# A change to a kernel

A Trainium2 kernel in Tile. Each change is traced through the code before it is run; then its result is given, and at the end why.

## The inputs

From the reference program:

~~~python
kernel_name = 'mk_gnn_ffn_d1_gnn_r8_7ced3d'
~~~

The reference program's inputs, by name, type and shape:

~~~text
x: float32 [12500, 256]
src: int32 [200000]
dst: int32 [200000]
L0_gnn_W1: float32 [256, 256]
L0_gnn_b1: float32 [256]
L0_gnn_W2: float32 [256, 256]
L0_gnn_b2: float32 [256]
L0_gnn_W3: float32 [256, 256]
L0_gnn_b3: float32 [256]
L0_ffn_attention_mask: float32 [8, 1, 1, 512]
L0_ffn_wr: float32 [256, 1]
L0_ffn_br: float32 [1]
L0_ffn_w1: float32 [256, 1024]
L0_ffn_b1: float32 [1024]
L0_ffn_w2: float32 [1024, 256]
L0_ffn_b2: float32 [256]
~~~

## The kernel

This version passes the check below. Parts that the changes do not touch are left out, as marked.

~~~python
import math
from contextlib import ExitStack
import concourse.bass as bass
import concourse.tile as tile
from concourse import mybir
from concourse._compat import with_exitstack
from concourse.bass import ds
F32 = mybir.dt.float32
BF16 = mybir.dt.bfloat16
I32 = mybir.dt.int32
AF = mybir.ActivationFunctionType
OP = mybir.AluOpType
AX = mybir.AxisListType
DVE = mybir.EngineType.DVE
P = 128
N = 12500
D = 256
E = 200000
H = 4 * D
NB = (N + P - 1) // P
TAIL = N - (NB - 1) * P
GT = 4
GE = GT * P
NT = (E + P - 1) // P
NG = (NT + GT - 1) // GT
TC = (NT + P - 1) // P
UG = (E + NB * (GE - 1)) // GE
UT = UG * GT
# ... lines 29 to 40 left out
WB = 4
NP = 4
HOT = NP * WB
PASSES = (3, NP, 2)
# ... lines 45 to 53 left out
    return int((E * p - 5 * math.sqrt(E * p * (1 - p))) // GE)
def groups_done(blocks):
    p = math.sqrt(min(blocks * P / N, 1.0))
    return min(NG, -int(-(E * p + 5 * math.sqrt(E * p * (1 - p))) // GE))
def pairs(b0):
    b = b0
    while b < NB:
        n = 1 if b + 2 >= NB and TAIL < P else min(2, NB - b)
# ... lines 62 to 68 stand in the diff
    ctx: ExitStack,
    tc: tile.TileContext,
    x: bass.AP,
    src: bass.AP,
    dst: bass.AP,
    gw1: bass.AP,
    gb1: bass.AP,
    gw2: bass.AP,
    gb2: bass.AP,
    gw3: bass.AP,
    gb3: bass.AP,
    wr: bass.AP,
    br: bass.AP,
    w1: bass.AP,
    b1: bass.AP,
    w2: bass.AP,
    b2: bass.AP,
    out: bass.AP,
):
    nc = tc.nc
    DC = D // P
    HK = H // P
    const = ctx.enter_context(tc.tile_pool(name="const", bufs=1))
    small = ctx.enter_context(tc.tile_pool(name="small", bufs=2))
    dram = ctx.enter_context(tc.tile_pool(name="dram", bufs=1, space=bass.MemoryType.DRAM))
    slots = dram.tile([P * UT, 2], I32, name="slots")
    counts = [dram.tile([NS, P, 2 * WB, HB * U], BF16, name=f"counts{p}") for p in range(NP)]
    owns = [dram.tile([NB * P, D], F32, name=f"own{i}") for i in range(3)]
    ys = dram.tile([NB * P, 2, D], F32, name="ys")
    tables = [dram.tile([NB * P, PARTS * D], BF16, name=f"table{i}") for i in range(3)]
    def rows(v, n):
        return bass.AP(tensor=v.tensor, offset=v.offset, ap=[[0, P], [1, n]])
# ... lines 101 to 112 left out
    before = const.tile([P, P], F32, name="before")
    nc.vector.tensor_scalar(before, col_less, 0.0, None, op0=OP.is_gt)
# ... lines 115 to 123 left out
    graph = of_graph.enter_context(tc.tile_pool(name="graph", bufs=1))
# ... lines 125 to 128 left out
    block_at = graph.tile([1, UG], I32, name="block_at")
    ring_at = graph.tile([1, 2, NG], I32, name="ring_at")
    cnt = graph.tile([P, NB], F32, name="cnt")
    unruly = graph.tile([1, 1], I32, name="unruly")
    bad = const.tile([P, 9], F32, name="bad")
    nc.vector.memset(bad, 0.0)
# ... lines 135 to 143 left out
    nc.vector.tensor_scalar(by_parity[:, :, 1], iota[:, :NB], float(NB), None, op0=OP.add)
# ... lines 145 to 151 left out
    nc.vector.tensor_scalar(odd_at, odd, float(NB), None, op0=OP.mult)
    own_half = graph.tile([P, P], F32, name="own_half")
    nc.vector.tensor_scalar(own_half, iota, float(U), None, op0=OP.is_ge)
# ... lines 155 to 161 left out
    def layer_product(pool, i):
        wt = pool.tile([P, DC, D], F32, name="gw", bufs=1)
# ... lines 164 to 169 left out
    def groups():
        b = 0
        while b < NB:
            n = min(GB, NB - b)
            if b + n == NB and TAIL < P and n > 1:
                n -= 1
            yield b, n
            b += n
# ... lines 178 to 183 left out
    def load_x(to):
        if TAIL < P:
            nc.gpsimd.memset(to[:, NB - 1, :], 0.0)
        for b, n in groups():
            move_rows(nc.sync, x, to[:, b : b + n, :], b, n, False)
    def first_stats(work, of):
# ... lines 190 to 192 left out
        def squares(b, n):
            for j in range(b, b + n):
                dump = work.tile([P, D], F32, name="dump")
                nc.scalar.activation(
                    dump, of[:, j, :], AF.Square, bias=less[:, j : j + 1], accum_out=square[:, j : j + 1]
                )
        last = None
        for b, n in groups():
            for j in range(b, b + n):
                dump = work.tile([P, D], F32, name="dump")
                nc.scalar.activation(dump, of[:, j, :], AF.Identity, accum_out=total[:, j : j + 1])
            nc.scalar.mul(less[:, b : b + n], total[:, b : b + n], -1.0 / D)
            if last is not None:
# ... lines 206 to 213 left out
    def in_lanes(steps):
        lanes = []
        steps = iter(steps)
        while True:
            lanes = [lane for lane in lanes if next(lane, "end") != "end"]
            lane = next(steps, None)
            if lane is not None:
                next(lane)
                lanes.append(lane)
            elif not lanes:
                break
    of_first = ExitStack()
    first_pool = of_first.enter_context(tc.tile_pool(name="first", bufs=2))
# ... lines 227 to 235 left out
    with ExitStack() as s:
        edges = s.enter_context(tc.tile_pool(name="tiles", bufs=1))
        psum = s.enter_context(tc.tile_pool(name="ps_tiles", bufs=2, space=bass.MemoryType.PSUM))
        nc.gpsimd.memset(lo, -1.0)
        of = []
        full = TC * P if E == TC * P * P else (TC - 1) * P
        for k, (v, fill) in enumerate(((dst, -1), (src, 0))):
# ... lines 243 to 246 left out
            more = E // P - full
            if more:
                nc.sync.dma_start(
                    raw[:more, TC - 1, :], v[full * P : (full + more) * P].rearrange("(t e) -> t e", e=P)
                )
            if ER:
                nc.sync.dma_start(
                    raw[more : more + 1, TC - 1, :ER], v[E - ER : E].rearrange("(t e) -> t e", t=1)
# ... lines 255 to 257 left out
            of.append(rawf)
        with nc.allow_non_contiguous_dma(reason="one target of each group"):
            q = NG // (DT // GT)
            nc.sync.dma_start(
                first_of[:q, :],
                bass.AP(tensor=dst.tensor, offset=dst.offset, ap=[[DT * P, q], [GE, DT // GT]]),
            )
            r = NG - q * (DT // GT)
            if r:
                nc.sync.dma_start(
                    first_of[q : q + 1, :r],
                    bass.AP(tensor=dst.tensor, offset=dst.offset + q * DT * P, ap=[[DT * P, 1], [GE, r]]),
# ... lines 270 to 272 left out
        for k, to in ((0, dt), (1, idx)):
            for c in range(0, TC, 4):
                n = min(4, TC - c)
                pt = psum.tile([P, 4, P], F32, name="pt0")
                for j in range(n):
                    nc.tensor.transpose(pt[:, j, :], of[k][:, c + j, :], ident)
# ... lines 279 to 286 left out
        if ER:
            no = edges.tile([P, 1], F32, name="no")
            nc.vector.tensor_scalar(no, dt[:, NT - 1 : NT], 0.0, float(2 * P), op0=OP.min, op1=OP.mult)
            nc.vector.tensor_tensor(lo[:, NT - 1 : NT], li[:, NT - 1 : NT], no, OP.add)
        p0 = psum.tile([P, NG], F32, name="p0")
        nc.tensor.matmul(p0, ones[0:1, :], dt[0:1, 0 : NG * GT : GT], start=True, stop=True)
        g0 = edges.tile([P, NG], I32, name="g0")
        nc.vector.tensor_copy(g0, p0)
        r0 = edges.tile([P, NG], I32, name="r0")
        nc.vector.tensor_scalar(r0, g0, P - 1, None, op0=OP.bitwise_and)
        rf = edges.tile([P, NG], F32, name="rf")
        nc.vector.tensor_copy(rf, r0)
        nc.vector.tensor_scalar(here[:, :NG], rf, pcol, None, op0=OP.is_le)
        nc.vector.tensor_scalar(there[:, :NG], rf, pcol, None, op0=OP.is_gt)
        b0 = edges.tile([1, NG], I32, name="b0")
        nc.vector.tensor_scalar(b0, g0[0:1, :], 7, None, op0=OP.logical_shift_right)
        nc.vector.tensor_scalar(block_at[:, :NG], b0, float(NB - 1), float(D), op0=OP.min, op1=OP.mult)
        b1_ = edges.tile([1, NG], I32, name="b1_")
        nc.vector.tensor_scalar(b1_, b0, 1, None, op0=OP.add)
        for k, v in enumerate((b0, b1_)):
            slot_k = edges.tile([1, NG], I32, name=f"slot{k}")
            nc.vector.tensor_scalar(slot_k, v, R - 1, None, op0=OP.bitwise_and)
            nc.vector.tensor_scalar(ring_at[:, k, :], slot_k, float(D), None, op0=OP.mult)
        far = edges.tile([P, NG, GT], F32, name="far")
        nc.vector.tensor_tensor(
            far, dt[:, : NG * GT].rearrange("p (g t) -> p g t", t=GT),
            p0[:, :, None].to_broadcast([P, NG, GT]), OP.subtract,
        )
        farf = far.rearrange("p g t -> p (g t)")
        nc.vector.scalar_tensor_tensor(farf, farf, -float(P - 1), farf, op0=OP.add, op1=OP.mult)
        if NT < NG * GT:
# ... lines 318 to 320 left out
        nc.vector.tensor_reduce(bad[:, 0:1], farf, AX.X, OP.max)
        least = edges.tile([1, NG], F32, name="least")
        nc.gpsimd.memset(least, -1.0)
        ends = [b + n for b, n in pairs(min(PASSES) * WB)] + [h * WB for h in PASSES]
        for e in sorted(set(ends)):
            if groups_done(e) < NG:
                nc.gpsimd.memset(least[:, groups_done(e) : groups_done(e) + 1], float(e * P))
        nc.vector.tensor_tensor(least, p0[0:1, :], least, OP.is_lt)
        nc.vector.tensor_reduce(bad[0:1, 8:9], least, AX.X, OP.max)
        for k, h in enumerate(sorted(set(PASSES))):
            t = first_group(h * WB) * GT
            nc.vector.tensor_scalar(bad[:, 2 + k : 3 + k], dt[:, t - 1 : t], float(h * WB * P), None, op0=OP.is_ge)
    with ExitStack() as s:
        hot = s.enter_context(tc.tile_pool(name="hot0", bufs=3))
        edges = s.enter_context(tc.tile_pool(name="count", bufs=1))
        ps_c = s.enter_context(tc.tile_pool(name="ps_c", bufs=1, space=bass.MemoryType.PSUM))
# ... lines 337 to 351 left out
        nc.vector.tensor_reduce(
            per, pcnt.rearrange("p w (g t) -> p g w t", t=GT), AX.X, OP.add
# ... lines 354 to 363 left out
        ps_d = s.enter_context(tc.tile_pool(name="ps_d", bufs=1, space=bass.MemoryType.PSUM))
        pdeg = ps_d.tile([P, NB], F32, name="pdeg")
        for g in range(DT // GT):
            for k, op in ((0, OP.is_ge), (1, OP.is_lt)):
# ... lines 368 to 376 left out
    def sort_edges():
        with ExitStack() as s:
            edges = s.enter_context(tc.tile_pool(name="edges", bufs=1))
            hot = s.enter_context(tc.tile_pool(name="hot", bufs=2))
            work = s.enter_context(tc.tile_pool(name="work", bufs=2))
            slot = edges.tile([P, UT, 2], I32, name="slot")
# ... lines 383 to 404 left out
            if ER:
                sent = edges.tile([P, 1], F32, name="sent")
                nc.vector.tensor_scalar(sent, pcol, float(ER), float(2 * NB), op0=OP.is_ge, op1=OP.mult)
                nc.vector.tensor_tensor(hi[:, EC:NCOL], hi[:, EC:NCOL], sent, OP.add)
            nc.gpsimd.memset(slot[:, :, 0], 0)
            nc.gpsimd.memset(slot[:, :, 1], -1)
            nc.sync.dma_start(slots.rearrange("(p u) k -> p (u k)", p=P), slot.rearrange("p u k -> p (u k)"))
            def one_hot(of, c, n, width, name):
                t = hot.tile([P, HC if name != "rank" else RC, width], BF16, name=f"oh_{name}")
                nc.vector.tensor_tensor(
                    t[:, :n, :],
                    of[:, c : c + n, None].to_broadcast([P, n, width]),
# ... lines 417 to 421 left out
            with tc.tile_pool(name="ps_deg", bufs=1, space=bass.MemoryType.PSUM) as psum:
                pdeg = psum.tile([P, NB], F32, name="pdeg2")
# ... lines 424 to 430 left out
                pn = psum.tile([P, 1], F32, name="pn")
                nc.tensor.matmul(pn[:NB], cnt, ones[:, 0:1], start=True, stop=True)
                n_i = edges.tile([P, 1], I32, name="n_i")
                nc.vector.tensor_scalar(n_i[:NB], pn[:NB], float(GE - 1), None, op0=OP.add)
# ... lines 435 to 438 left out
                pb = psum.tile([1, NB], F32, name="pb")
                nc.tensor.matmul(pb, n_t[:NB], before[:NB, :NB], start=True, stop=True)
                nc.vector.tensor_scalar(base, pb, float(GE), None, op0=OP.mult)
                pe = psum.tile([P, 1], F32, name="pe")
# ... lines 443 to 448 left out
                pu = psum.tile([1, UG], F32, name="pu")
                nc.tensor.matmul(pu, ones[:NB, 0:1], past[:NB, :], start=True, stop=True)
                nc.vector.tensor_scalar(block_at, pu, float(NB - 1), float(D), op0=OP.min, op1=OP.mult)
            nc.vector.memset(here, 1.0)
            nc.vector.memset(there, 0.0)
            psum = s.enter_context(tc.tile_pool(name="ps_sort", bufs=2, space=bass.MemoryType.PSUM))
            def rank(c, n, base, pos):
                oh = one_hot(hi, c, n, NB, "rank")
                pr = psum.tile([P, RC + 1, NB], F32, name="pr")
# ... lines 458 to 467 left out
                nc.vector.tensor_reduce(pos, own[:, :n, :], AX.X, OP.add)
                return nxt
            scattered = []
            def scatter(c, n, pos):
# ... lines 472 to 476 left out
                nc.vector.scalar_tensor_tensor(
                    at[:, :n], pi[:, 1, :n], float(UT), pi[:, 2, :n], op0=OP.mult, op1=OP.add
                )
                for j in range(n):
                    m = ER if c + j == EC else P
                    st = nc.gpsimd.indirect_dma_start(
                        out=slots,
                        out_offset=bass.IndirectOffsetOnAxis(ap=at[:m, j : j + 1], axis=0),
# ... lines 485 to 487 left out
                    tc.declare_no_dep(st.ins, group="scatter", reason="each edge has a place of its own")
                    tc.add_to_no_dep_group("scatter", st.ins)
                    scattered.append(st.ins.name)
# ... lines 491 to 497 left out
            ld = nc.sync.dma_start(slot.rearrange("p u k -> p (u k)"), slots.rearrange("(p u) k -> p (u k)", p=P))
            landed = mybir.DependencyInfo(mybir.DependencyClass.Sync, mybir.DependencyReason.DATA)
            for name in scattered:
                tc.add_manual_dep(ld.ins, name, landed, reason="every edge is in its place")
            nc.vector.tensor_copy(idx, slot[:, :, 0])
            nc.vector.tensor_copy(lo, slot[:, :, 1])
    with tc.tile_pool(name="begin", bufs=1) as work, tc.tile_pool(
        name="ps_b", bufs=1, space=bass.MemoryType.PSUM
    ) as psum:
        pt = psum.tile([P, 1], F32, name="pt_b")
# ... lines 508 to 510 left out
        pa = psum.tile([P, HOT], F32, name="pa_b")
# ... lines 512 to 514 left out
        nc.vector.tensor_scalar(reach, pa, float(E - P * len(CHUNKS)), None, op0=OP.is_gt)
        nc.vector.tensor_reduce(bad[:, 4:5], reach, AX.X, OP.max)
        nc.vector.tensor_scalar(begin, pa, float(E - P * len(CHUNKS)), None, op0=OP.min)
        for c in range(1, len(CHUNKS)):
            nc.vector.tensor_scalar(more_at[:, c - 1 : c], begin[:, 0:1], float(c * P), None, op0=OP.add)
        cap = work.tile([P, HOT], F32, name="cap")
        nc.vector.memset(cap[:, 1:PAIRED], float(P))
        nc.vector.memset(cap[:, PAIRED:], float(U))
        have = work.tile([P, len(CHUNKS)], F32, name="have")
        for c, m in enumerate(CHUNKS):
            nc.vector.memset(have[:, c : c + 1], float(m))
        nc.vector.tensor_scalar(have, have, pcol, float(P), op0=OP.is_gt, op1=OP.mult)
        nc.vector.tensor_reduce(cap[:, 0:1], have, AX.X, OP.add)
        over = work.tile([P, HOT], F32, name="over")
        nc.vector.tensor_scalar(cap[:, 0:1], cap[:, 0:1], -1.0, None, op0=OP.add)
        nc.vector.tensor_tensor(over, cnt[:, :HOT], cap, OP.is_gt)
        nc.vector.tensor_reduce(bad[:, 5:6], over, AX.X, OP.max)
# ... lines 532 to 537 left out
    upper = {}
    lower = {}
# ... lines 540 to 542 left out
    def sums_of(i, b, n, work, sums):
        kind, t = sums
        if kind == "whole":
# ... lines 546 to 548 left out
        yield
        yield
        yield
        at = b % R if kind == "ring" else b
        nc.vector.tensor_tensor(own[:, :n, :], own[:, :n, :], t[:, at : at + n, :], OP.add)
        if kind == "ring":
            clear(b, n, t)
        return own
    def next_rows(i, b, n, pools, sums):
        work, turn, prod, w = pools
        s = yield from sums_of(i, b, n, work, sums)
# ... lines 560 to 572 left out
        yield
        pt = turn.tile([P, 2, DC, P], F32, name="pt")
        for j in range(n):
            for c in range(DC):
                nc.tensor.transpose(pt[:, j, c, :], z[:, j, c * P : (c + 1) * P], ident)
        zt = work.tile([P, 2, DC, P], F32, name="zt")
        if i < 0:
            nc.vector.tensor_copy(zt[:, :n], pt[:, :n])
        else:
            nc.scalar.copy(zt[:, :n], pt[:, :n])
        yield
        ph = prod.tile([P, 2, D], F32, name="ph")
        for j in range(n):
            for c in range(DC):
                nc.tensor.matmul(
                    ph[:, j, :], zt[:, j, c, :], w["w"][:, c, :], start=(c == 0), stop=(c == DC - 1)
                )
        yield
# ... lines 591 to 598 left out
        yield
# ... lines 600 to 602 left out
        yield
        nc.vector.tensor_tensor(parts[:, :n, 2, :], rest[:, :n, :], parts[:, :n, 1, :], OP.subtract)
        nc.sync.dma_start(
            tables[i + 1][b * P : (b + n) * P, :].rearrange("(n p) d -> p n d", p=P),
            parts[:, :n].rearrange("p n k d -> p n (k d)"),
        )
        yield
    def first_table(w, of):
# ... lines 611 to 619 stand in the diff
        if sums[0] == "whole":
# ... lines 621 to 627 stand in the diff
                t, s[:, j, :], dis[:, b + j : b + j + 1], w["b"], op0=OP.mult, op1=OP.add
            )
            nc.vector.tensor_tensor(both[:, j, 1, :], t, xt[:, j, :], OP.add)
        mv = small.tile([P, 2, 2], F32, name="mv2")
        for j in range(n):
            st = small.tile([P, nc.vector.BN_STATS_DIM], F32, name="st")
            nc.vector.bn_stats(st, both[:, j, 1, :])
            nc.vector.bn_aggr(mv[:, j, :], st)
        sd = small.tile([P, 2], F32, name="sd2")
        nc.scalar.activation(sd[:, :n], mv[:, :n, 1], AF.Sqrt, bias=eps)
# ... lines 638 to 644 stand in the diff
                z[:, j, :], a, mv[:, j, 0:1], rs[:, j : j + 1], op0=OP.subtract, op1=OP.mult
            )
            t = work.tile([P, D], F32, name="t")
            nc.vector.scalar_tensor_tensor(
                t, z[:, j, :], 1.0, w["r"], op0=OP.mult, op1=OP.mult, accum_out=weight[:, b + j : b + j + 1]
            )
            nc.vector.tensor_tensor(a, a, z[:, j, :], OP.add)
        yield
        pt = turn.tile([P, DC, 2, P], F32, name="pt")
# ... lines 654 to 662 stand in the diff
            for k in range(k0, k0 + 2):
                for c in range(DC):
                    nc.tensor.matmul(
                        ph[:, k - k0, : n * P], w["1"][:, c, k * P : (k + 1) * P], zt[:, c, :n, :],
                        start=(c == 0), stop=(c == DC - 1),
                    )
# ... lines 669 to 675 stand in the diff
                nc.tensor.matmul(
# ... lines 677 to 690 stand in the diff
        g = min(under_way[0], NG - 1)
        upper[g] = min(upper.get(g, NB), b + R - 1)
    def sum_groups(i, g0, g1, last, to, msg, work, psum, beside=None):
        kind, t = to
        tf = t.rearrange("p b d -> p (b d)")
        for g in range(g0, g1):
            if (g - g0) % VG == 0:
                n = min(VG, g1 - g)
                at = [
                    nc.values_load_multi_w_load_instructions(
# ... lines 701 to 703 left out
                        max_val=most,
                        skip_runtime_bounds_check_because="never negative, and held to the last block",
                    )[1]
                    for row, most in (
                        ((ring_at[:, 0, :], (R - 1) * D), (ring_at[:, 1, :], (R - 1) * D)) if kind == "ring"
                        else ((block_at, (NB - 1) * D),)
# ... lines 710 to 714 left out
            for j in range(tiles):
                m.append(msg.tile([P, PARTS * D], BF16, name="m"))
                nc.gpsimd.indirect_dma_start(
# ... lines 718 to 720 left out
                    in_offset=bass.IndirectOffsetOnAxis(ap=idx[:, u + j : u + j + 1], axis=0),
# ... lines 722 to 724 left out
            if (g - g0) % 2 == 0:
                pm2 = psum.tile([P, 2, D], F32, name="pm")
            pm = pm2[:, (g - g0) % 2, :]
            for j in range(tiles):
# ... lines 729 to 733 left out
                if beside is not None and j < tiles - 1:
                    beside(g, (g - g0 + (j + 1) / tiles) / (g1 - g0))
            now = [a[(g - g0) % VG] for a in at]
            under_way[0] = g
            for mask, b in ((here, now[0]), (there, now[1] if kind == "ring" else now[0] + D)):
                sums = tf[:, ds(b, D)]
                nc.vector.scalar_tensor_tensor(sums, pm, mask[:, g : g + 1], sums, op0=OP.mult, op1=OP.add)
            under_way[0] = g + 1
            if beside is not None:
                beside(g + 1, (g + 1 - g0) / (g1 - g0))
    edge_at = bass.AP(tensor=src.tensor, offset=src.offset, ap=[[E, 1], [1, E]])
    def build_pools(s):
        return [s.enter_context(p) for p in (
            tc.tile_pool(name="list", bufs=2), tc.tile_pool(name="keys", bufs=2), tc.tile_pool(name="hots", bufs=6),
            tc.tile_pool(name="unit", bufs=2), tc.tile_pool(name="ps_unit", bufs=2, space=bass.MemoryType.PSUM),
        )]
    def pass_pools(s):
        return [s.enter_context(p) for p in (
            tc.tile_pool(name="rows", bufs=5), tc.tile_pool(name="cols", bufs=2), tc.tile_pool(name="back", bufs=1),
            tc.tile_pool(name="ps_hot", bufs=1, space=bass.MemoryType.PSUM),
        )]
    def build_cost(p):
        cost = 0
        for w in range(p * WB, (p + 1) * WB):
            cost += 2 * (len(CHUNKS) if w == 0 else 1)
            cost += sum(CHUNKS) if w == 0 else P if w < PAIRED else U
        return cost
    def build_counts(p, turn, work, keep, hot, unit, ps_u):
        if True:
            def listed(w, c, m, keys):
# ... lines 764 to 766 left out
                nc.gpsimd.indirect_dma_start(
                    out=raw[:m, :], out_offset=None, in_=edge_at,
                    in_offset=bass.IndirectOffsetOnAxis(ap=at, axis=1),
# ... lines 770 to 775 left out
                if paired:
                    for k in range(2):
                        nc.vector.tensor_scalar(
                            valid[:, k * U : (k + 1) * U], iota[:, :U], deg_odd[:, k, w : w + 1], None, op0=OP.is_lt
# ... lines 780 to 788 left out
                else:
                    limit = work.tile([P, 1], F32, name="limit_l")
                    nc.vector.tensor_scalar(limit, deg_of[:, w : w + 1], -float(c * P), None, op0=OP.add)
                    nc.vector.tensor_scalar(valid, iota, limit, None, op0=OP.is_lt)
# ... lines 793 to 796 left out
                pl = turn.tile([P, 2, P], F32, name="pt")
# ... lines 798 to 802 left out
            for w in range(p * WB, (p + 1) * WB):
# ... lines 804 to 806 left out
                keys = keep.tile([P, 2, sum(chunks)], F32, name="keys0" if w == 0 else "keys", bufs=1 if w == 0 else 2)
                for c, m in enumerate(chunks):
                    listed(w, c, P if paired else m, keys[:, :, first_col[c] : first_col[c] + m])
                    yield 2
                width = 2 * NB if paired else NB
                for h in range(2):
                    a = unit.tile([P, NB, U], BF16, name="a")
                    for j in range(0, U, 4):
                        pa = ps_u.tile([P, NB, 4], F32, name="pa")
                        most = 1
                        for k in range(0, 4, width // NB):
                            node = h * U + j + k
                            col = node * NB // width
                            cs = [c for c, m in enumerate(chunks) if col < m]
                            most = max(most, len(cs))
                            for c in cs:
# ... lines 823 to 834 left out
                                yield 1
                        nc.scalar.copy(a[:, :, j : j + 4], pa)
                        if most > 2:
                            top = hot.tile([P, 1], F32, name="top")
                            nc.vector.tensor_reduce(top, pa.rearrange("p n j -> p (n j)"), AX.X, OP.max)
                            nc.vector.scalar_tensor_tensor(
                                bad[:, 6:7], top, 255.0, bad[:, 6:7], op0=OP.is_gt, op1=OP.max
                            )
                    nc.vector.tensor_tensor(a[:, w, :], a[:, w, :], ident[:, h * U : (h + 1) * U], OP.add)
                    nc.sync.dma_start(
                        counts[w // WB][:, :, w % WB * 2 + h, :].rearrange("c l x -> l c x"),
                        a.rearrange("p (c n) j -> p c (n j)", c=NS),
                    )
    def hot_pass(i, p, turn, dones, rows_p, cols_p, back, ps):
        if True:
            sums = [ps.tile([P, WB * P], F32, name=f"sum{h}") for h in range(2)]
            t_cols = {}
            def load(c):
                if c < NS:
                    t_cols[c] = cols_p.tile([P, 2 * WB, HB, U], BF16, name="t_cols")
                    nc.sync.dma_start(t_cols[c].rearrange("p u n j -> p u (n j)"), counts[p][c])
            load(0)
            for c in range(NS):
                load(c + 1)
                for n in range(HB):
# ... lines 860 to 862 left out
                    for h in range(2):
                        for part in range(PARTS):
                            f = part * D + h * P
                            nc.tensor.matmul(
                                sums[h], t_row[:, f : f + P], t_cols[c][:, :, n, :],
                                start=(b == 0 and part == 0), stop=(b == NB - 1 and part == PARTS - 1),
                            )
                        yield 2
            for h in range(2):
                turned = back.tile([P, WB * P], F32, name=f"turned{h}")
                nc.scalar.copy(turned, sums[h])
                sums[h] = turned
                yield 2
            for k in range(0, WB, 2):
                pk = turn.tile([P, 2, DC, P], F32, name="pt")
                for j in range(2):
                    for h in range(2):
                        nc.tensor.transpose(pk[:, j, h, :], sums[h][:, (k + j) * P : (k + j + 1) * P], ident)
                done = dones.tile([P, 2, D], F32, name="done")
                nc.vector.tensor_copy(done.rearrange("p n d -> p (n d)"), pk.rearrange("p n c d -> p (n c d)"))
                yield 2
                yield (p * WB + k, 2, ("whole", done))
    def sorted_check():
        with tc.tile_pool(name="order", bufs=1) as work:
            two = []
            full = (TC - 1) * P
            for k, fill in ((0, -1), (1, N)):
# ... lines 890 to 893 left out
                left = E - k - full * P
                m = left // P
# ... lines 896 to 898 left out
                if left > m * P:
                    nc.sync.dma_start(
                        t[m : m + 1, TC - 1, : left - m * P], v[(full + m) * P : E - k].rearrange("(t e) -> t e", t=1)
                    )
                two.append(t)
            down = work.tile([P, TC, P], F32, name="down")
            nc.vector.tensor_tensor(down, two[0], two[1], OP.is_gt)
            yield 4
            nc.vector.tensor_reduce(bad[:, 1:2], down.rearrange("p c e -> p (c e)"), AX.X, OP.max)
            yield 4
    def layer_pools(s, bufs):
        msg = s.enter_context(tc.tile_pool(name="msg", bufs=bufs))
        work = s.enter_context(tc.tile_pool(name="ohs", bufs=5))
        psum = s.enter_context(tc.tile_pool(name="ps_sum", bufs=2, space=bass.MemoryType.PSUM))
        return msg, work, psum
    def after_pools(s, bufs=1, banks=1):
        work = s.enter_context(tc.tile_pool(name="after", bufs=bufs))
# ... lines 916 to 921 stand in the diff
        if i < 2:
            w["w"] = layer_product(pool, i + 1)
        else:
            w["r"] = on_all(pool, wr, D, "wrt")
            w["b2"] = on_all(pool, b2, D, "b2t")
            w["1"] = pool.tile([P, DC, H], F32, name="w1t")
            nc.scalar.dma_start(w["1"], w1.rearrange("(c p) h -> p c h", p=P))
# ... lines 929 to 933 left out
    def layer(i):
        hot_blocks = PASSES[i] * WB
        g_first = first_group(hot_blocks)
        waiting = [(groups_done(b + n), b, n, ("ring", ring)) for b, n in pairs(hot_blocks)]
        made = BUILT[i]
        before_now = sum(BUILT[:i])
        junk = (hot_blocks - R // 2, R // 2)
# ... lines 941 to 950 stand in the diff
            def all_parts():
                builds = [(before_now + k, build_cost(before_now + k)) for k in range(made)]
                passes = list(range(PASSES[i]))
                ready = before_now
                side = sorted_check() if i == 1 else None
                while passes or builds:
                    b = p = None
                    b_cost = p_cost = 0
                    if builds:
                        k, b_cost = builds.pop(0)
                        b = build_counts(k, mine[1], *for_build)
                    if passes and passes[0] < ready:
                        k = passes.pop(0)
                        p_cost = pass_cost
                        p = hot_pass(i, k, mine[1], dones, *for_pass)
                    done_b = done_p = 0
                    while b is not None or p is not None:
                        if p is None or (b is not None and done_b * p_cost <= done_p * b_cost):
                            step = next(b, None)
                            if step is None:
                                b = None
                                ready += 1
                                continue
                            done_b += step
                            yield step
                        else:
                            step = next(p, None)
                            if step is None:
                                p = None
                            elif isinstance(step, tuple):
                                waiting.append((0, *step))
                            else:
                                done_p += step
                                yield step
                    if side is not None:
                        yield from side
                        side = None
            cost = PASSES[i] * pass_cost + sum(build_cost(before_now + k) for k in range(made)) + (8 if i == 1 else 0)
            it = all_parts()
            done = 0
# ... lines 991 to 1008 stand in the diff
                    junk_at = None
# ... lines 1010 to 1016 stand in the diff
                    done += step
# ... lines 1018 to 1039 stand in the diff
        with ExitStack() as s:
            whole = s.enter_context(tc.tile_pool(name="whole", bufs=1)).tile([P, NB + 1, D], F32, name="acc")
            load_x(whole)
            with tc.tile_pool(name="first2", bufs=2) as work:
                first_norm(*first_stats(work, whole))
                first_table(layer_product(work, 0), whole)
            for i in range(3):
                with ExitStack() as t:
                    w = layer_weights(t, i)
                    nc.vector.memset(whole, 0.0)
                    with ExitStack() as u:
# ... lines 1051 to 1074 stand in the diff
            bits = weight.bitcast(I32)
            sign = sel.tile([P, NB], I32, name="sign")
            nc.vector.tensor_scalar(
                sign, bits, 31, -(1 << 31), op0=OP.arith_shift_right, op1=OP.bitwise_or
            )
            key = sel.tile([P, NB], I32, name="key")
            nc.vector.tensor_tensor(key, bits, sign, OP.bitwise_xor)
            half = sel.tile([P, 2, NB], I32, name="half")
# ... lines 1083 to 1088 left out
            if TAIL < P:
                valid = sel.tile([P, 1], F32, name="valid")
                nc.vector.tensor_scalar(valid, pcol, float(TAIL), None, op0=OP.is_lt)
# ... lines 1092 to 1095 left out
            def count(keys, than, op):
# ... lines 1097 to 1099 left out
                total = psum.tile([P, 1], F32, name="total")
                nc.tensor.matmul(total, ones, own, start=True, stop=True)
                return total
            def kth(keys, k, name):
                cur = sel.tile([P, 1], F32, name=f"cur_{name}")
                nc.vector.memset(cur, 0.0)
                for bit in (12, 8, 4, 0):
                    own = small.tile([P, 15], F32, name="own15")
                    to = small.tile([P, 15], F32, name="to")
                    nc.vector.tensor_scalar(to, iota_1f[:, :15], float(1 << bit), cur, op0=OP.mult, op1=OP.add)
                    for j in range(15):
                        hit = small.tile([P, NB], F32, name="hit")
# ... lines 1112 to 1117 stand in the diff
                    step = small.tile([P, 1], F32, name="step")
                    nc.vector.tensor_scalar(enough, total, k, None, op0=OP.is_ge, op1=OP.add, accum_out=step)
                    nc.vector.scalar_tensor_tensor(cur, step, float(1 << bit), cur, op0=OP.mult, op1=OP.add)
                return cur
            def left(k, total, name):
                t = sel.tile([P, 1], F32, name=name)
                nc.vector.tensor_scalar(t, total, k, -1.0, op0=OP.subtract, op1=OP.mult)
                return t
            iota_1f = sel.tile([P, 16], F32, name="iota_1f")
            nc.vector.tensor_scalar(iota_1f, iota[:, :16], 1.0, None, op0=OP.add)
            chi = kth(khi, float(KSEL), "hi")
            k_lo = left(float(KSEL), count(khi, chi, OP.is_gt), "k_lo")
# ... lines 1130 to 1134 left out
            k_tie = left(k_lo, count(klo, clo, OP.is_gt), "k_tie")
            tie = sel.tile([P, NB], F32, name="tie")
            nc.vector.tensor_scalar(tie, klo, clo, None, op0=OP.is_equal)
            pc = psum.tile([P, 1], F32, name="total")
# ... lines 1139 to 1141 left out
            prior = psum.tile([P, NB], F32, name="prior")
            nc.tensor.matmul(prior, before, tie, start=True, stop=False)
            nc.tensor.matmul(prior, n_tie[:NB].to_broadcast([NB, P]), before[:NB, :NB], start=False, stop=True)
            taken = sel.tile([P, NB], F32, name="taken")
            nc.vector.tensor_scalar(taken, prior, k_tie, None, op0=OP.is_lt)
            nc.vector.tensor_tensor(taken, taken, tie, OP.mult)
            for k, c in ((khi, chi), (klo, clo)):
                more = sel.tile([P, NB], F32, name="more")
                nc.vector.tensor_scalar(more, k, c, None, op0=OP.is_gt)
# ... lines 1151 to 1166 stand in the diff
    of_first.close()
    with tc.tile_pool(name="ring", bufs=1) as of_ring:
        ring = of_ring.tile([P, R, D], F32, name="ring")
# ... lines 1170 to 1189 stand in the diff
        any_bad = work.tile([P, 1], F32, name="any_bad")
        nc.vector.tensor_reduce(any_bad, bad, AX.X, OP.max)
        nc.vector.tensor_scalar(any_bad, any_bad, 0.0, None, op0=OP.is_gt)
        pb = psum.tile([1, 1], F32, name="pb_f")
        nc.tensor.matmul(pb, any_bad, ones[:, 0:1], start=True, stop=True)
        nc.vector.tensor_scalar(unruly, pb, 1.0, None, op0=OP.min)
    is_unruly = nc.values_load(
# ... lines 1197 to 1205 left out
def kernel(**inputs):
# ... lines 1207 to 1211 left out
    for name in _INS:
# ... lines 1213 to 1216 left out
        args.append(nc.dram_tensor(f"in_{name}_dram", a.shape, mybir.dt.from_np(a.dtype), kind="ExternalInput").ap())
    args.append(nc.dram_tensor("out_0_dram", (N, D), F32, kind="ExternalOutput").ap())
# ... lines 1219 to 1222 left out
~~~

## The check

Each version is built for the chip and then run in the instruction-level simulator with its race detector on. The run must end, and the outputs must be finite and agree with the reference within bounds. A version can fail by a data race, a semaphore race, a deadlock, NaN or inf, wrong values, a read of memory that it has not written, or a refusal by the build. The simulator fills memory that was never written with NaN and refuses most reads of bytes that still belong to an earlier tile. Tile gives a tile its slot at its first write; tiles of one tag take their slots in the order in which the code first writes them, while other ready work may be reordered; a deadlock over slots is found when the kernel is built.

## Change 1, to the kernel above

~~~diff
--- before.py
+++ after.py
@@ -62,7 +62,8 @@
         yield b, n
         b += n
 R = 16
-YB = 18
+KEPT = 88
+YB = 9
 PARTS = 3
 @with_exitstack
 def kernel_body(
@@ -611,9 +612,9 @@
         with ExitStack() as s:
             pools = (*after_pools(s, 3, 3), {"w": w})
             in_lanes(next_rows(-1, b, n, pools, ("whole", of)) for b, n in pairs(0))
-    def last_rows(b, n, pools, sums):
+    def last_rows(b, n, pools, sums, ffn_work, kept, kept_rows, ffns):
         work, turn, prod, w = pools
-        xt = work.tile([P, 2, D], F32, name="xt2")
+        xt = work.tile([P, 2, D], F32, name="xt2", bufs=2)
         if b + n == NB and TAIL < P:
             nc.vector.memset(xt[:, :n, :], 0.0)
         move_rows(nc.scalar, x, xt[:, :n, :], b, n, False)
@@ -621,7 +622,8 @@
             yield
             yield
         s = yield from sums_of(2, b, n, work, sums)
-        both = work.tile([P, 2, 2, D], F32, name="both", bufs=2)
+        keep = kept is not None and b >= KEPT
+        both = kept.tile([P, n, 2, D], F32, name=f"both{b}") if keep else ffn_work.tile([P, 2, 2, D], F32, name="both", bufs=3)
         for j in range(n):
             t = work.tile([P, D], F32, name="t")
             nc.vector.scalar_tensor_tensor(
@@ -638,7 +640,7 @@
         yield
         rs = small.tile([P, 2], F32, name="rs2")
         nc.vector.reciprocal(rs[:, :n], sd[:, :n])
-        z = work.tile([P, 2, D], F32, name="z")
+        z = work.tile([P, 2, D], F32, name="z", bufs=2)
         for j in range(n):
             a = both[:, j, 1, :]
             nc.vector.tensor_scalar(
@@ -654,9 +656,13 @@
         for j in range(n):
             for c in range(DC):
                 nc.tensor.transpose(pt[:, c, j, :], z[:, j, c * P : (c + 1) * P], ident)
-        zt = work.tile([P, DC, 2, P], F32, name="zt")
+        zt = kept.tile([P, DC, n, P], F32, name=f"zt{b}") if keep else ffn_work.tile([P, DC, 2, P], F32, name="zt", bufs=3)
         nc.scalar.copy(zt[:, :, :n, :], pt[:, :, :n, :])
-        yield "ffn"
+        ffns.append((b, n, zt, both, keep))
+        if keep:
+            kept_rows[b] = n, both
+        yield
+    def ffn_rows(b, n, zt, both, keep, w, work, prod):
         ht = work.tile([P, HK, 2 * P], F32, name="ht")
         for k0 in range(0, HK, 2):
             ph = prod.tile([P, 2, 2 * P], F32, name="ph3", bufs=2)
@@ -669,7 +675,7 @@
                 nc.scalar.activation(
                     ht[:, k, : n * P], ph[:, k - k0, : n * P], AF.Gelu_apprx_tanh, bias=w["b1"][:, k : k + 1]
                 )
-            yield "ffn"
+            yield
         py = prod.tile([P, 2, D], F32, name="py", bufs=1)
         for j in range(n):
             for k in range(HK):
@@ -677,14 +683,13 @@
                     py[:, j, :], ht[:, k, j * P : (j + 1) * P], w["2"][:, k, :], start=(k == 0), stop=(k == HK - 1)
                 )
                 if k == HK // 2 - 1:
-                    yield "ffn"
-            yield "ffn"
+                    yield
+            yield
         for j in range(n):
             nc.vector.tensor_tensor(both[:, j, 0, :], py[:, j, :], w["b2"], OP.add)
-        nc.sync.dma_start(ys[b * P : (b + n) * P, :, :].rearrange("(n p) k d -> p n k d", p=P), both[:, :n])
-        yield "ffn"
-    def after(i, b, n, pools, sums):
-        return next_rows(i, b, n, pools, sums) if i < 2 else last_rows(b, n, pools, sums)
+        if not keep:
+            nc.sync.dma_start(ys[b * P : (b + n) * P, :, :].rearrange("(n p) k d -> p n k d", p=P), both[:, :n])
+        yield
     under_way = [0]
     def clear(b, n, ring):
         nc.vector.memset(ring[:, b % R : b % R + n, :], 0.0)
@@ -916,6 +921,10 @@
         turn = s.enter_context(tc.tile_pool(name="ps_turn", bufs=banks, space=bass.MemoryType.PSUM))
         prod = s.enter_context(tc.tile_pool(name="ps_prod", bufs=banks, space=bass.MemoryType.PSUM))
         return work, turn, prod
+    def ffn_pools(s):
+        return s.enter_context(tc.tile_pool(name="ffn", bufs=1)), s.enter_context(
+            tc.tile_pool(name="ps_ffn", bufs=1, space=bass.MemoryType.PSUM)
+        )
     def layer_weights(s, i):
         pool = s.enter_context(tc.tile_pool(name=f"weights{i}", bufs=1))
         w = {"b": on_all(pool, layer_w[i][1], D, "gb")}
@@ -941,10 +950,16 @@
         lower[g_first] = max(lower.get(g_first, 0), junk[0])
         with ExitStack() as s:
             w = layer_weights(s, i)
-            pools = layer_pools(s, (30, 30, 20)[i])
-            mine = (*after_pools(s), w)
-            dones = s.enter_context(tc.tile_pool(name="dones", bufs=WB))
+            kept = s.enter_context(tc.tile_pool(name="kept", bufs=1)) if i == 2 else None
+            of_ffn = ffn_pools(s) if i == 2 else None
+            ffns = []
+            ffn = []
+            under_ffn = []
+            kept_rows = {}
             h = ExitStack()
+            dones = (s if i < 2 else h).enter_context(tc.tile_pool(name="dones", bufs=WB))
+            mine = (*after_pools(h), w)
+            pools = layer_pools(h, (30, 30, 20)[i])
             for_pass = pass_pools(h)
             for_build = build_pools(h) if made else None
             pass_cost = 4 * NB + 4 + WB
@@ -991,18 +1006,30 @@
             slot = 0
             lanes = []
             junk_at = groups_done(hot_blocks)
-            def go_on(g):
+            def after(b, n, sums):
+                return next_rows(i, b, n, mine, sums) if i < 2 else last_rows(b, n, mine, sums, of_ffn[0], kept, kept_rows, ffns)
+            def go_on(g, most=1):
                 for lane in list(lanes):
-                    if lane is lanes[0] or lane[1] != "ffn":
-                        lane[1] = next(lane[0], "end")
-                        if lane[1] == "end":
-                            lanes.remove(lane)
-                if not lanes or (len(lanes) == 1 and lanes[0][1] == "ffn"):
+                    if next(lane, "end") == "end":
+                        lanes.remove(lane)
+                if len(lanes) < most:
                     ready = next((x for x in waiting if x[0] <= g), None)
                     if ready is not None:
                         waiting.remove(ready)
-                        lanes.append([after(i, *ready[1:3], mine, ready[3]), None])
-                        lanes[-1][1] = next(lanes[-1][0])
+                        lanes.append(after(*ready[1:]))
+                        next(lanes[-1])
+            def ffn_on(all_of_them=False):
+                if not ffn:
+                    k = next((x for x in ffns if all_of_them or not x[4]), None)
+                    if k is None:
+                        return False
+                    ffns.remove(k)
+                    ffn.append(ffn_rows(*k, w, *of_ffn))
+                    under_ffn.append(k)
+                if next(ffn[0], "end") == "end":
+                    ffn.clear()
+                    under_ffn.clear()
+                return True
             def beside(g, share):
                 nonlocal done, slot, junk_at
                 if junk_at is not None and g >= junk_at:
@@ -1010,7 +1037,7 @@
                     b0 = junk[0]
                     for b in range(b0, b0 + junk[1], 2):
                         clear(b, 2, ring)
-                while done < min(1.0, share / 0.88) * cost:
+                while done < min(1.0, share / (0.88 if i < 2 else 0.55)) * cost:
                     step = next(it, None)
                     if step is None:
                         break
@@ -1018,22 +1045,39 @@
                 slot += 1
                 if i == 2 or slot % 2 == 0:
                     go_on(g)
+                if i == 2 and (slot % 2 == 0 or len([x for x in ffns if not x[4]]) > 1):
+                    ffn_on()
             sum_groups(i, g_first, NG, NT, ("ring", ring), *pools, beside=beside)
             for _ in it:
                 pass
             if i == 2:
                 while lanes or waiting:
-                    go_on(NG)
+                    go_on(NG, 2)
+                    ffn_on()
                 h.close()
+                ring_check(s.enter_context(tc.tile_pool(name="order2", bufs=1)))
+                choose_and_add(lambda: ffn_on(True), kept_rows, lambda: [x[0] for x in ffns + under_ffn])
             else:
                 for lane in lanes:
-                    for _ in lane[0]:
+                    for _ in lane:
                         pass
                 with ExitStack() as t:
                     left = list(waiting)
                     h.close()
-                    more = (*after_pools(t, 2, 2), w)
-                    in_lanes(after(i, b, n, more, of) for _, b, n, of in left)
+                    mine = (*after_pools(t, 2, 2), w)
+                    in_lanes(after(b, n, of) for _, b, n, of in left)
+    def ring_check(work):
+        bound = work.tile([1, 2, NG], F32, name="bound")
+        nc.gpsimd.memset(bound[:, 0, :], float(NB * D))
+        nc.gpsimd.memset(bound[:, 1, :], -1.0)
+        for g, b in upper.items():
+            if b < NB:
+                nc.gpsimd.memset(bound[:, 0, g : g + 1], float((b - 1) * D))
+        for g, b in lower.items():
+            nc.gpsimd.memset(bound[:, 1, g : g + 1], float(b * D))
+        for k, op in enumerate((OP.is_gt, OP.is_lt)):
+            nc.vector.tensor_tensor(bound[:, k, :], block_at[:, :NG], bound[:, k, :], op)
+        nc.vector.tensor_reduce(bad[0:1, 7:8], bound.rearrange("p k g -> p (k g)"), AX.X, OP.max)
     def any_order():
         sort_edges()
         degrees_done()
@@ -1051,24 +1095,31 @@
                         sum_groups(i, 0, UG, UT, ("all", whole), *layer_pools(u, 12))
                     mine = (*after_pools(t, 1 if i == 2 else 2, 1 if i == 2 else 2), w)
                     if i == 2:
+                        of_ffn = ffn_pools(t)
                         for b, n in pairs(0):
-                            for _ in after(i, b, n, mine, ("all", whole)):
+                            ffns = []
+                            for _ in last_rows(b, n, mine, ("all", whole), of_ffn[0], None, None, ffns):
+                                pass
+                            for _ in ffn_rows(*ffns[0], w, *of_ffn):
                                 pass
                     else:
-                        in_lanes(after(i, b, n, mine, ("all", whole)) for b, n in pairs(0))
-        choose_and_add()
-    def choose_and_add():
+                        in_lanes(next_rows(i, b, n, mine, ("all", whole)) for b, n in pairs(0))
+        choose_and_add(lambda: False, {}, list)
+    def choose_and_add(beside, kept_rows, waiting):
         with ExitStack() as s:
             sel = s.enter_context(tc.tile_pool(name="sel", bufs=1))
-            psum = s.enter_context(tc.tile_pool(name="ps_sel", bufs=2, space=bass.MemoryType.PSUM))
+            psum = s.enter_context(tc.tile_pool(name="ps_sel", bufs=1, space=bass.MemoryType.PSUM))
             work = s.enter_context(tc.tile_pool(name="add", bufs=YB))
             loaded = {}
             def load(b, n):
+                while any(b <= x < b + n for x in waiting()):
+                    beside()
                 loaded[b] = work.tile([P, GB, 2, D], F32, name="y4")
                 nc.sync.dma_start(
                     loaded[b][:, :n], ys[b * P : (b + n) * P, :, :].rearrange("(n p) k d -> p n k d", p=P)
                 )
-            ahead = list(groups())
+            ahead = [x for x in groups() if x[0] not in kept_rows and (not kept_rows or x[0] < KEPT)]
+            in_hbm = list(ahead)
             while ahead and len(loaded) < YB:
                 load(*ahead.pop(0))
             nc.vector.tensor_scalar(weight, weight, brt, None, op0=OP.add)
@@ -1112,6 +1163,8 @@
                         nc.vector.tensor_scalar(
                             hit, keys, to[:, j : j + 1], None, op0=OP.is_ge, op1=OP.add, accum_out=own[:, j : j + 1]
                         )
+                    for _ in range(3):
+                        beside()
                     total = psum.tile([P, 15], F32, name="total15")
                     nc.tensor.matmul(total, ones, own, start=True, stop=True)
                     enough = small.tile([P, 15], F32, name="enough")
@@ -1151,16 +1204,23 @@
                 nc.vector.tensor_tensor(taken, taken, more, OP.add)
             factor = sel.tile([P, NB], F32, name="factor")
             nc.vector.tensor_tensor(factor, taken, weight, OP.mult)
-            for k, (b, n) in enumerate(groups()):
-                if ahead and k > 0:
-                    load(*ahead.pop(0))
-                y = loaded[b]
+            def combine(y, b, n):
                 for j in range(n):
                     nc.vector.scalar_tensor_tensor(
                         y[:, j, 0, :], y[:, j, 0, :], factor[:, b + j : b + j + 1], y[:, j, 1, :],
                         op0=OP.mult, op1=OP.add,
                     )
                 move_rows(nc.scalar, out, y[:, :n, 0, :], b, n, True)
+            for k, (b, n) in enumerate(in_hbm):
+                if ahead and k > 0:
+                    load(*ahead.pop(0))
+                combine(loaded[b], b, n)
+                for _ in range(3):
+                    beside()
+            while beside():
+                pass
+            for b, (n, y) in sorted(kept_rows.items()):
+                combine(y, b, n)
     degrees_done()
     first_norm(*of_x)
     first_table(first_w, x_all)
@@ -1170,20 +1230,6 @@
         nc.vector.memset(ring, 0.0)
         for i in range(3):
             layer(i)
-    with tc.tile_pool(name="order2", bufs=1) as work:
-        bound = work.tile([1, 2, NG], F32, name="bound")
-        nc.gpsimd.memset(bound[:, 0, :], float(NB * D))
-        nc.gpsimd.memset(bound[:, 1, :], -1.0)
-        for g, b in upper.items():
-            if b < NB:
-                nc.gpsimd.memset(bound[:, 0, g : g + 1], float((b - 1) * D))
-        for g, b in lower.items():
-            nc.gpsimd.memset(bound[:, 1, g : g + 1], float(b * D))
-        wrong = work.tile([1, 2, NG], F32, name="wrong")
-        nc.vector.tensor_tensor(wrong[:, 0, :], block_at[:, :NG], bound[:, 0, :], OP.is_gt)
-        nc.vector.tensor_tensor(wrong[:, 1, :], block_at[:, :NG], bound[:, 1, :], OP.is_lt)
-        nc.vector.tensor_reduce(bad[0:1, 7:8], wrong.rearrange("p k g -> p (k g)"), AX.X, OP.max)
-    choose_and_add()
     with tc.tile_pool(name="flag", bufs=1) as work, tc.tile_pool(
         name="ps_flag", bufs=1, space=bass.MemoryType.PSUM
     ) as psum:
~~~

### Trace

1. Hunks in order.
- Constants: `KEPT = 88` is new; `YB` goes 18 → 9 (slots of "y4").
- `last_rows`: takes the ffn pool, `kept`, `kept_rows` and `ffns`. "xt2" and "z" get bufs=2. "both" and "zt" come from "kept" (a name per block) or from "ffn" with bufs=3.
- `ffn_rows`: split off, with "ht", "ph3" and "py" in "ffn" and "ps_ffn". Kept rows skip the DMA to `ys`.
- `ffn_pools` is new. `layer` reorders its pools, and `dones`, `after_pools` and `layer_pools` move into `h` (for i<2 `dones` stays in `s`).
- `go_on(g, most)`, `ffn_on`, pacing by 0.55 in layer 2.
- `ring_check` and `choose_and_add` move into layer 2. `ps_sel` goes to bufs=1.
- `any_order` runs `last_rows` and then `ffn_rows`.
- `choose_and_add`: `load` waits on pending FFNs, `combine` is factored out, kept rows are combined last. The old tail block is removed.

2. Which blocks are kept? NB = 98, TAIL = 84. Layer 2 has PASSES[2] = 2, so 8 hot blocks. `pairs(8)` gives (8,2)…(94,2), then `b + 2 >= NB` makes (96,1) and (97,1). Kept: 88, 90, 92, 94, 96, 97, ten blocks in all. The hot "whole" blocks are 0–7. No pair straddles 88.

3. Do `in_hbm` and `kept_rows` together cover every block once? The filter is `x[0] not in kept_rows and (not kept_rows or x[0] < KEPT)`. The value of GB is left out; with 2 or 4 (the tile is named "y4"), 88 is a group boundary and the groups below it cover 0–87. Block 97 is alone among the kept rows, so `move_rows` meets the ragged tail with n=1. Covered for those GB.

4. Arguments. `ffns.append((b, n, zt, both, keep))` and `ffn_rows(*k, w, *of_ffn)` match `(b, n, zt, both, keep, w, work, prod)`. `after(*ready[1:])` gives (b, n, sums). In `any_order`, `kept` is None, so `keep` is False and `ffns[0]` exists when `last_rows` ends. `after` reads `mine` late; for i<2 the old lanes are run out before `mine` is rebound and before the leftovers are made. Nothing dangles.

5. PSUM in layer 2. ps_sum has "pm" [P,2,256] fp32 = 2 KiB, two banks. ps_turn has "pt", one. ps_ffn has "ph3" twice and "py", three. ps_hot has two. Total 8, if no build runs in layer 2. Formerly ps_prod held the same three, so the total is unchanged; ps_prod now receives no tile in layer 2. In `choose_and_add` ps_ffn still holds 3; "ps_sel" passed with bufs=2 inside 8 banks, so it has at most 4 tags, now at most 4 banks: 7 in all. Fits.

6. Can one slot of "total" or "total15" hurt? `total15` is written by one matmul and read by `enough` before the next round. `count` returns `total`, and `left` reads it at once; "k_tie" is likewise made before `pc` takes the tag. Nothing reads an older total after the next first write. Closed by `left(k_lo, count(klo, clo, OP.is_gt), "k_tie")`.

7. SBUF. Kept: 10 blocks × (2 KiB both + 1 KiB zt) = 30 KiB. Ffn: both 3×4, zt 3×2, ht 8 = 26 KiB. The removed uses in "after" are about both 8, zt 2 and ht 8. So layer 2 grows by some 42 KiB. The build pools absent from layer 2 leave room ("a" alone is 98·64·2 bytes × 2 = 24.5 KiB if U is 64), and msg has 20 slots rather than 30. The widths of cols, rows, ohs and the constants are left out, so the total cannot be formed; this remains the main unseen risk. In `choose_and_add` "y4" with GB=4 is 9×8 = 72 KiB against 144 before, while ring 16, weights about 19, kept 30 and ffn 26 now stay open: 163 against 144, plus the rest. The Trainium skill's SBUF page gives about 208 KiB usable. Not decided by the printed lines.

8. Pool nesting. For i=2: weights, kept, ffn on `s`; then dones, after, msg and the pass pools on `h`. `h.close()` frees the top of the stack, then "order2" goes on `s`. For i<2 `dones` is on `s` and outlives `h`, as the leftover ("whole", done) needs. In layer 2 `dones` dies with `h`; is a `done` still to be read? The loop `while lanes or waiting` runs every `last_rows` to its end first, and `ffn_rows` reads only zt, both and weights, which are on `s`. Closed.

9. Slots of "both" and "zt" (3). First trip: block 8 is pushed, `ffn_on` takes it. With two unkept entries queued, one under way and a lane making a fourth, the fourth first write waits for the oldest `both`. Can the oldest finish? Its FFN needs its zt, "ht" (one slot, freed by the previous FFN), ps_ffn and weights. None of these is taken by the blocked lane. The blocked lane may hold own and xt2; later lanes and the hot pass's "pt" wait behind it, but the FFN does not need "pt". No cycle. FFNs are taken in the order of `ffns`, and kept entries use their own tiles, so skipping them blocks nothing.

10. Two lanes in the drain, `go_on(NG, 2)`. "mv2", "sd2", "rs2" come from `small` with bufs=2; xt2 and z have 2. `own` is made in left-out lines, possibly with one slot: lane B's first write then waits for lane A's reads, which need A's own loads, the ring and the slots of "t" and "both" (step 9). "t" and "pt" are used without a yield between. A third lane starts only after one is removed. No cycle.

11. Ring: is a slot read too late with one lane at a time? `clear` records `upper` for the group under way, and `ring_check` compares `block_at` with it, flagging column 7 of `bad`. It now runs after every layer-2 clear was traced, so `upper` and `lower` are complete. The lanes are shorter since the FFN left them, which helps their pace. A violation would lead to the `any_order` fallback.

12. `ring_check` writes its comparison over its own input: `bound[:, k, :], block_at[:, :NG], bound[:, k, :]`. Same element, same shape, one partition, fp32 output. The Trainium skill's VectorE page warns of partial overlap for two-port single-source modes; this is a two-source op with an exact overlap, so it does not apply. Both halves were filled by the memsets. Column 7 of `bad` is read only later, in the flag block.

13. `ys`: is a group loaded before it is written? `while any(b <= x < b + n for x in waiting())` calls `beside`, and `waiting` includes `under_ffn`, cleared only after the generator ends, past the DMA. So every store is traced before its load. `ys` is a tile of the dram pool, so the read-after-write is ordered by Tile through semaphores. The loop ends, since `ffn_on(True)` always advances the first entry.

14. Kept rows: `both[:, j, 0, :]` is first written in `ffn_rows`. `while beside(): pass` empties `ffn` and `ffns` before the first `combine(y, b, n)`; column 1 comes from `last_rows`. `ffn_on(True)` returns False only when nothing is left. No unwritten bytes.

15. "y4" with 9 slots: 22 groups if GB=4. Groups 0–8 are loaded first; at k=1 group 9 takes the slot of group 0, already combined at k=0; the last, 21, is loaded at k=13. `any_order` follows the same pattern with all groups, `list()` giving an empty list for `waiting`.

16. `weight` is read and changed in `choose_and_add` after every `last_rows` was traced, and `ffn_rows` does not touch it. The interleaved FFN steps share no tag with "sel", "small" or "add".

17. Forecast: no ordering, slot or coverage fault follows from the printed lines. The riskiest new access is the kept `both` read in `combine`, closed by `while beside(): pass`; second is the `ys` load, closed by the `waiting()` loop. The residual risk is SBUF space, with a refusal by the build if the unseen pools leave too little. The version is expected to pass.

Verdict before the run: it passes the check (chance of passing: 77 in 100).

### Result

The version passed the check. It also gave the right result on a Trainium2 chip.

## Why change 1 passed

A near version produced NaN or inf:

~~~text
NonfiniteError: ys_71 has 131072 nan elements, 50%
~~~

From that version to this one (the hunks that bear on the fault; 11 others are left out):

~~~diff
--- before.py
+++ after.py
@@ -1020,7 +1025,9 @@
                         return False
                     ffns.remove(k)
-                    ffn.append(ffn_rows(*k, mine))
+                    ffn.append(ffn_rows(*k, w, *of_ffn))
+                    under_ffn.append(k)
                 if next(ffn[0], "end") == "end":
                     ffn.clear()
+                    under_ffn.clear()
                 return True
             def beside(g, share):
@@ -1049,5 +1056,6 @@
                     ffn_on()
                 h.close()
-                choose_and_add(lambda: ffn_on(True), kept_rows)
+                ring_check(s.enter_context(tc.tile_pool(name="order2", bufs=1)))
+                choose_and_add(lambda: ffn_on(True), kept_rows, lambda: [x[0] for x in ffns + under_ffn])
             else:
                 for lane in lanes:
@@ -1092,4 +1113,6 @@
             loaded = {}
             def load(b, n):
+                while any(b <= x < b + n for x in waiting()):
+                    beside()
                 loaded[b] = work.tile([P, GB, 2, D], F32, name="y4")
                 nc.sync.dma_start(
~~~

The place most easily broken is the `ys` load. `choose_and_add` can now start while FFN rows that are not kept still owe their store `ys[b * P : (b + n) * P, :, :]`. Tile orders accesses in the order the code traces them, so a load traced ahead of that store reads unwritten DRAM, and the later store merely waits for the read.

`while any(b <= x < b + n for x in waiting())` calls `beside()` until no row of the group is queued or under way. `under_ffn` is needed beside `ffns`, because `ffns.remove(k)` drops a row when its FFN starts, well before its DMA.

The near version's `load` had no such loop, and its `choose_and_add(lambda: ffn_on(True), kept_rows)` passed no list. Its message, `ys_71 has 131072 nan elements, 50%`, implies 262144 elements, which is P·4·2·D. That is likely one load of four blocks, half of it not yet stored: 131072 = 2·P·2·D, one pair. The message does not name the pair. The last hot pair is likely, since its `waiting.append((0, *step))` comes only in `for _ in it`, after `sum_groups`, while groups 0 onward are loaded first. The deciding rule is the one stated under the check: the simulator fills unwritten memory with NaN.

The trace in hindsight. Step 13 decided it: it quoted the `waiting()` loop and saw that `under_ffn` is cleared only after the store. The recounted figures stand: ten kept blocks, 30 KiB kept, 26 KiB ffn, 42 KiB growth, 163 against 144, group 21 loaded at k=13. Step 17 ranked this load second, behind the kept `both` read.

Step 3 assumed GB; the message's 262144 elements make 4 likely. Step 7 rested on left-out widths and took the build pools as absent from layer 2, though `BUILT` is not printed. The pass settles that the SBUF space fits. It also settles for this version the left-out `own` slots of step 10.

To carry over. When a consumer of a DRAM tile is moved ahead of, or interleaved with, generators that write it, check that each load is traced after its store, counting entries already taken off the queue but not finished.
